# A change to a kernel

A Trainium2 kernel in Tile. Each change is traced through the code before it is run; then its result is given, and at the end why.

## The inputs

The reference program's inputs, by name, type and shape:

~~~text
x: float32 [16, 64, 256]
ctx_1024: float32 [16, 1601, 256]
L0_xattn_Wq: float32 [256, 256]
L0_xattn_bq: float32 [256]
L0_xattn_Wk: float32 [256, 256]
L0_xattn_bk: float32 [256]
L0_xattn_Wv: float32 [256, 256]
L0_xattn_bv: float32 [256]
L0_xattn_Wo: float32 [256, 256]
L0_xattn_bo: float32 [256]
L0_attn_weight_q: float32 [256, 256]
L0_attn_weight_k: float32 [256, 256]
L0_attn_weight_v: float32 [256, 256]
L0_attn_theta: float32 [256]
L0_ffn_in_proj_w: float32 [768, 256]
L0_ffn_in_proj_b: float32 [768]
L0_ffn_out_proj_w: float32 [256, 256]
L0_ffn_out_proj_b: float32 [256]
L0_ffn_ln1_g: float32 [256]
L0_ffn_ln1_b: float32 [256]
L0_ffn_ln2_g: float32 [256]
L0_ffn_ln2_b: float32 [256]
L0_ffn_wg: float32 [256, 8]
L0_ffn_w1: float32 [8, 256, 1024]
L0_ffn_b1: float32 [8, 1024]
L0_ffn_w2: float32 [8, 1024, 256]
L0_ffn_b2: float32 [8, 256]
L1_xattn_norm_w: float32 [256]
L1_xattn_norm_b: float32 [256]
L1_xattn_norm1_w: float32 [256]
L1_xattn_norm1_b: float32 [256]
L1_xattn_Wq: float32 [256, 256]
L1_xattn_bq: float32 [256]
L1_xattn_Wk: float32 [256, 256]
L1_xattn_bk: float32 [256]
L1_xattn_Wv: float32 [256, 256]
L1_xattn_bv: float32 [256]
L1_xattn_Wo: float32 [256, 256]
L1_xattn_bo: float32 [256]
L1_attn_input_weights: float32 [256, 256]
L1_attn_xis: float32 [256]
L1_attn_proj_matrix: float32 [256, 256]
L1_ffn_q_node_w: float32 [15, 256]
L1_ffn_q_node_b: float32 [15]
L1_ffn_q_w1: float32 [16, 256, 64]
L1_ffn_q_b1: float32 [16, 64]
L1_ffn_q_w2: float32 [16, 64, 256]
L1_ffn_q_b2: float32 [16, 256]
L1_ffn_k_node_w: float32 [15, 256]
L1_ffn_k_node_b: float32 [15]
L1_ffn_k_w1: float32 [16, 256, 64]
L1_ffn_k_b1: float32 [16, 64]
L1_ffn_k_w2: float32 [16, 64, 256]
L1_ffn_k_b2: float32 [16, 256]
L1_ffn_v_node_w: float32 [15, 256]
L1_ffn_v_node_b: float32 [15]
L1_ffn_v_w1: float32 [16, 256, 64]
L1_ffn_v_b1: float32 [16, 64]
L1_ffn_v_w2: float32 [16, 64, 256]
L1_ffn_v_b2: float32 [16, 256]
~~~

## The kernel

This version passes the check below. Parts that the changes do not touch are left out, as marked.

~~~python
import math
from contextlib import ExitStack
import concourse.bass as bass
import concourse.tile as tile
from concourse import mybir
from concourse._compat import with_exitstack
from concourse.masks import make_identity
F32 = mybir.dt.float32
I32 = mybir.dt.int32
AF = mybir.ActivationFunctionType
ALU = mybir.AluOpType
AX = mybir.AxisListType
PSUM = bass.MemoryType.PSUM
P = 128
D = 256
B = 16
NQ = 64
NT = B * NQ
NB = NT // P
S = 1601
NC = 13
TAIL = S - 12 * P
SCH = [(0, 512), (512, 512), (1024, 512), (1536, S - 1536)]
PARTS = [(0, 4, 4 * P), (4, 3, 3 * P), (7, 3, 3 * P), (10, 3, S - 10 * P)]
# ... lines 25 to 31 stand in the diff
VALUE_STEPS = (2, 1, 1, 2, 2, 2, 2, 1)
NEG = -3.0e38
MASKED = -1.0e30
EPS = 1e-5
GAMMA = 0.96875
TOP_K = 32
# ... lines 38 to 43 stand in the diff
COLS = {}
_at = 0
for _name, _n in (
# ... lines 47 to 55 left out
ROWS = ("L0_xattn_bo", "mha_bv", "mha_bo", "ln1_g", "ln1_b", "ln2_g", "ln2_b",
        "L1_bq", "L1_bv", "L1_bo", "xis")
NODES = 15
NROWS = len(ROWS) * D + 3 * NODES
@with_exitstack
def perceiver_kernel(
    ctx: ExitStack,
    tc: tile.TileContext,
    x_in: bass.AP,
    mem: bass.AP,
    cols_in: bass.AP,
    rows_in: bass.AP,
    w_x0: bass.AP,
    w_ret: bass.AP,
    w_mha: bass.AP,
    w_gate: bass.AP,
    moe_w1: bass.AP,
# ... lines 73 to 81 left out
):
    nc = tc.nc
    const = ctx.enter_context(tc.tile_pool(name="const", bufs=1))
    small = ctx.enter_context(tc.tile_pool(name="small", bufs=3))
# ... lines 86 to 92 left out
    X = const.tile([P, NB, D], F32, name="X")
# ... lines 94 to 99 left out
    rows = const.tile([P, NROWS], F32, name="rows")
    def col(name, i):
        at, n = COLS[name]
        assert i < n
        return cols[:, at + i : at + i + 1]
    def row(name):
        at = ROWS.index(name) * D
        return rows[:, at : at + D]
# ... lines 108 to 115 left out
    nc.scalar.activation(small.tile([P, 1], F32, name="root"), eps, AF.Sqrt)
# ... lines 117 to 123 left out
    def moments(src, k0, n, scale=1.0, bias=eps):
        st = small.tile([P, NB, 6], F32, name="ln_st", tag="ln_st")
        mv = small.tile([P, NB, 2], F32, name="ln_mv", tag="ln_mv")
# ... lines 127 to 129 left out
        rstd = small.tile([P, NB], F32, name="ln_rstd", tag="ln_rstd")
# ... lines 131 to 134 left out
    def layernorm(dst, src, scale=1.0, bias=eps, halves=HALVES, shared=False):
        for k0, n in halves:
            mv, rstd = moments(src, k0, n, scale, bias)
            if shared:
                off = small.tile([P, NB], F32, name="ln_off", tag="ln_off")
# ... lines 140 to 142 left out
            for k in range(n):
                if shared and k % 2:
                    nc.scalar.activation(
                        dst[:, k0 + k, :], src[:, k0 + k, :], AF.Identity,
                        bias=off[:, k : k + 1], scale=rstd[:, k : k + 1],
# ... lines 148 to 153 left out
    def transposed(src, pool, write, halves=(0, 1)):
# ... lines 155 to 168 left out
    def project_T(pool, w, src, write, halves=(0, 1)):
# ... lines 170 to 208 left out
    order = {mybir.EngineType.PE, mybir.EngineType.DVE, mybir.EngineType.Activation}
    with ExitStack() as ph:
# ... lines 211 to 213 left out
        work = ph.enter_context(tc.tile_pool(name="x0_work", bufs=2))
# ... lines 215 to 220 left out
        xnT = act.tile([P, 2, NT], F32, name="xnT", tag="b")
# ... lines 222 to 224 left out
        def normed_half(half):
            xn = act.tile([P, NB // 2, D], F32, name="xn", tag=f"a{half}")
            k0, n = HALVES[half]
            mv, rstd = moments(X, k0, n)
# ... lines 229 to 266 left out
                    pt = ps_m.tile([P, 512], F32, name="pt", tag="mm")
# ... lines 268 to 275 left out
        def scored_part(k, memTs, sco, c):
# ... lines 277 to 289 left out
            nc.scalar.activation(
                sco[:, n0 : n0 + n], sc[:, 0:n], AF.Identity, bias=qbk[:, k : k + 1],
                scale=1.0 / 16.0,
# ... lines 293 to 328 left out
                pt = ps_m.tile([P, 512], F32, name="pt", tag="mm")
# ... lines 330 to 392 left out
        with tc.manual_schedule(engines=order):
            xn = normed_half(0)
            turned_half(0, xn, (nc.scalar.copy, nc.vector.tensor_copy))
            xn = normed_half(1)
# ... lines 397 to 408 left out
            for k in range(NB):
# ... lines 410 to 418 left out
                next(choice)
                def between():
                    next(last, None)
                def behind():
                    next(choice, None)
# ... lines 424 to 427 left out
                else:
# ... lines 429 to 432 left out
                    outputs(0, lambda k, ps: nc.scalar.copy(taken[:, k : k + 2, :], ps))
                    nc.gpsimd.tensor_tensor(X[:, 0:4, :], X[:, 0:4, :], taken, ALU.add)
                last = gather(k, mems.pop(k), *chosen)
            for _ in last:
# ... lines 437 to 445 left out
    ps_early = early.enter_context(
        tc.tile_pool(name="x1_ps_e", bufs=2, space=PSUM, reuse_waits="tile")
# ... lines 448 to 468 stand in the diff
        mv = small.tile([P, NC, 2], F32, name="m_mv", tag="m_mv")
        nc.gpsimd.memset(mv[:, 12, :], 1.0)
        for c in range(NC):
            m = chunk(c)
            nc.vector.bn_stats(out=st[0:m, c, :], in_=mt[0:m, c, :])
            nc.vector.bn_aggr(out=mv[0:m, c, :], in_=st[0:m, c, :])
            yield
        rstd, nmean = inverse_root(mv[:, :, 1], mv[:, :, 0], NC, "m")
        for c in range(NC):
            m = chunk(c)
            nc.gpsimd.tensor_scalar(
                mt[0:m, c, :], mt[0:m, c, :], nmean[0:m, c : c + 1], rstd[0:m, c : c + 1],
# ... lines 481 to 483 left out
    def turned_mem(mt, mT, pool):
        for part, dc in TURN_STEPS:
            c0, nch, n = PARTS[part]
            pt = pool.tile([P, 512], F32, name="pt", tag="mm")
# ... lines 488 to 494 left out
            nc.scalar.activation(
                mT[:, dc, c0 * P : c0 * P + n], pt[:, 0:n], AF.Identity,
                bias=col("L1_norm_b", dc), scale=col("L1_norm_w", dc),
# ... lines 498 to 501 left out
    def keys(mT, kT, pool):
        for part, oc in KEY_STEPS:
            c0, _, n = PARTS[part]
# ... lines 505 to 545 left out
    def fetch(b):
        mems[b] = load_mem(memp, b)
        return normalise(mems[b])
    def run(steps):
        for _ in steps:
            pass
    for i in range(2):
        kvs_of[i] = x1.enter_context(tc.tile_pool(name=f"x1_kv{i}", bufs=1, reuse_waits="tile"))
    with ExitStack() as ph:
# ... lines 555 to 564 left out
        nc.scalar.activation(decay, diff, AF.Exp, scale=math.log(GAMMA))
# ... lines 566 to 593 left out
        xn = act.tile([P, NB, D], F32, name="xn")
        xnT = act.tile([P, 2, NT], F32, name="xnT")
# ... lines 596 to 640 left out
    with ExitStack() as ph:
        wp = ph.enter_context(tc.tile_pool(name="ff_w", bufs=1, reuse_waits="tile"))
        keep = ph.enter_context(tc.tile_pool(name="ff_keep", bufs=1, reuse_waits="tile"))
        dram = ph.enter_context(
            tc.tile_pool(name="ff_dram", bufs=1, space=bass.MemoryType.DRAM)
# ... lines 646 to 661 left out
        with ExitStack() as sub:
            act = sub.enter_context(tc.tile_pool(name="mha_act", bufs=1, reuse_waits="tile"))
            work = sub.enter_context(tc.tile_pool(name="mha_work", bufs=2, reuse_waits="tile"))
            wp = sub.enter_context(
                tc.tile_pool(name="mha_w", bufs=1, side="right", reuse_waits="tile")
            )
            w = load_square(wp, w_mha, 4, "w_mha")
            ps_e, ps_o = (
                sub.enter_context(
                    tc.tile_pool(name=name, bufs=2, space=PSUM, reuse_waits="tile")
# ... lines 672 to 674 left out
            same = act.tile([P, 8, 16], F32, name="same")
# ... lines 676 to 702 left out
            for gg in range(NB // 2):
                aTs = []
                for par, pool in ((0, ps_e), (1, ps_o)):
# ... lines 706 to 726 left out
                    rs = small.tile([P, 4], F32, name="rs", tag="rs")
# ... lines 728 to 731 left out
                    pt = ps_m.tile([P, 4, P], F32, name="pt", tag="mm")
# ... lines 733 to 758 left out
        def scaled(dst, src, g, then, halves=HALVES):
            for k0, n in halves:
                mv, rstd = moments(src, k0, n)
# ... lines 762 to 777 left out
        with ExitStack() as sub:
            act = sub.enter_context(tc.tile_pool(name="moe_act", bufs=1, reuse_waits="tile"))
            work = sub.enter_context(tc.tile_pool(name="moe_work", bufs=2, reuse_waits="tile"))
            ew = sub.enter_context(tc.tile_pool(name="moe_ew", bufs=2, reuse_waits="tile"))
# ... lines 782 to 789 left out
                b2 = ew.tile([1, D], F32, name="b2", tag="b2")
# ... lines 791 to 803 left out
            before = act.tile([P, P], F32, name="before")
# ... lines 805 to 894 left out
            for queue, (e0, n) in zip((nc.sync, nc.sync), HALVES):
# ... lines 896 to 899 left out
                for one in sent:
                    tc.add_manual_dep(
# ... lines 902 to 905 left out
                        reason="rows of disp",
# ... lines 907 to 910 left out
            for e in range(NE):
                w1, w2, b2 = experts.pop(e) if e in experts else load_expert(e)
# ... lines 913 to 940 left out
        ps_m = x1.enter_context(
            tc.tile_pool(
                name="x1_ps_m", bufs=4, space=PSUM, side="right", reuse_waits="tile"
            )
        )
        act = x1.enter_context(
            tc.tile_pool(name="x1_act", bufs=1, side="right", reuse_waits="tile")
# ... lines 948 to 966 left out
        def turned_queries(half):
            def write(c, half, ps):
                nc.scalar.activation(
                    qnT[:, c, half * 512 : (half + 1) * 512], ps, AF.Identity,
                    bias=col("L1_norm_b", c), scale=col("L1_norm_w", c),
# ... lines 972 to 989 left out
        def returned(k, mv, dst):
            back = qn[:, k, :]
            nc.gpsimd.indirect_dma_start(
                out=back, out_offset=None, in_=done,
                in_offset=bass.IndirectOffsetOnAxis(ap=from_row[:, k : k + 1], axis=0),
# ... lines 995 to 1011 left out
        def root(mv, scale, bias):
            rstd = small.tile([P, 4], F32, name="b_rstd", tag="b_rstd", bufs=2)
# ... lines 1014 to 1017 left out
        with tc.manual_schedule(engines=order):
            for k in range(4):
                returned(k, mvs[0][:, k, :], xa[:, k, :])
            rstd = root(mvs[0], 1.0, eps)
            for k in range(4):
                summed(k, xa[:, k, :], rstd[:, k : k + 1], mvs[1][:, k, :])
            rstd = root(mvs[1], 1.0 + EPS, eps2)
            off = small.tile([P, 4], F32, name="b_off", tag="b_off", bufs=1)
# ... lines 1026 to 1028 left out
            for k in range(4):
                if k % 2:
                    nc.scalar.activation(
                        qn[:, k, :], X[:, k, :], AF.Identity,
                        bias=off[:, k : k + 1], scale=rstd[:, k : k + 1],
# ... lines 1034 to 1047 left out
        ps = ps_m.tile([P, 2, D], F32, name="ps_n", tag="mm")
# ... lines 1049 to 1060 left out
    def second_half():
        rs, _ = inverse_root(mvs[2][:, :, 1], mvs[2][:, :, 0], 4, "c")
        mv = mvs[0]
# ... lines 1064 to 1068 left out
        rs, off = inverse_root(mv[:, :, 1], mv[:, :, 0], 4, "c", 1.0 + EPS, EPS * EPS)
# ... lines 1070 to 1085 left out
    slots_in, slots_out = (
# ... lines 1087 to 1095 left out
    home = {}
# ... lines 1097 to 1114 left out
    def first_homes():
# ... lines 1116 to 1137 left out
        before = misc[:, 122:250]
# ... lines 1139 to 1143 left out
        for at, base in ((896, 0), (944, -1)):
# ... lines 1145 to 1172 left out
        for f in range(3):
            at = COLS["qkv"[f] + "_b1"][0]
            for s in range(2):
                nc.sync.dma_start(
                    out=home["M"][16 * f + s : 16 * (f + 1) : 2, 3072:3136],
                    in_=cols_in[s * 64 : (s + 1) * 64, at : at + 8].rearrange("h m -> m h"),
                )
    def misc_of(name):
        misc = home["C"][:, 3072:3328]
        if name == "nodes":
            return misc[:, 0:90].rearrange("p (c n) -> p c n", c=2)
# ... lines 1184 to 1192 stand in the diff
        return home["M"][:, 2048:3072] if i == 3 else home["V1"][:, 0:1024]
    def by_tokens(place):
# ... lines 1195 to 1201 stand in the diff
            nc.vector.bn_stats(out=st[:, k, :], in_=src[:, k, :])
# ... lines 1203 to 1214 stand in the diff
            pt = ps_m.tile([P, 512], F32, name="pt4", tag="mm")
            for j in range(4):
                nc.tensor.transpose(
                    pt[:, j * P : (j + 1) * P], src[:, j, c * P : (c + 1) * P], ident
# ... lines 1219 to 1230 left out
                        stop=(dc == 1),
                    )
            write(k, ps)
    def after_attention(h):
        k0 = h * 4
        Xh = X[:, k0 : k0 + 4, :]
        b0, b1, b2, b3 = (block_of(i) for i in ((0, 1, 2, 3) if h == 0 else (1, 2, 3, 4)))
        wrf = home["A"][:, 2048:3072].rearrange("p (n c o) -> p n c o", n=2, c=2)
        iwT, gT = wrf[:, 0, :, :], wrf[:, 1, :, :]
        nab = home["A"][:, 3072:3328]
        wfT = spare_rows[:, 0:512].rearrange("p (c o) -> p c o", c=2)
        oh, on, onT = by_tokens(b0), by_tokens(b1), by_features(b2)
        nc.sync.dma_start(
            out=oh,
# ... lines 1245 to 1248 left out
        def rates(dst, src, sq, n):
            for rc in range(2):
                rcs = slice(rc * P, (rc + 1) * P)
                pf = ps_m.tile([P, 512], F32, name="pf", tag="mm")
                for dc in range(2):
                    nc.tensor.matmul(
                        pf[:, 0:n], lhsT=gT[:, dc, rcs], rhs=src[:, dc, :],
                        start=(dc == 0), stop=False,
                    )
                for dc in range(2):
                    nc.tensor.matmul(
                        pf[:, 0:n], lhsT=nab[:, rcs], rhs=sq[:, dc, :],
                        start=False, stop=(dc == 1),
                    )
                nc.scalar.activation(dst[:, rc, :], pf[:, 0:n], AF.Exp, bias=col("xis", rc))
                yield
        if h == 0:
            nc.gpsimd.tensor_tensor(
                gT, gT, row("xis").unsqueeze(1).to_broadcast([P, 2, D]), ALU.mult
            )
            nc.gpsimd.tensor_tensor(nab, row("xis"), row("xis"), ALU.mult)
            nc.gpsimd.tensor_scalar(nab, nab, -0.5, None, ALU.mult)
# ... lines 1271 to 1317 stand in the diff
            for dc in range(2):
                nc.tensor.matmul(
                    ps[:, k, :],
                    lhsT=xnT[:, dc, k * P : (k + 1) * P],
# ... lines 1322 to 1328 left out
        at = spare_rows[:, at0 + 180 : at0 + 360].rearrange("p (k n) -> p k n", n=NODES)
        cur = spare_rows[:, at0 + 360 : at0 + 372]
        bit = spare_rows[:, at0 + 372 : at0 + 384]
        nc.vector.tensor_tensor(
            way.rearrange("p (k f) n -> p k (f n)", f=3), ps,
            rows[:, len(ROWS) * D :].unsqueeze(1).to_broadcast([P, 4, n3]), ALU.add,
# ... lines 1335 to 1339 left out
        for _ in range(3):
            nc.vector.tensor_tensor(
                at, misc_of("node").unsqueeze(1).to_broadcast(wide),
                cur.unsqueeze(2).to_broadcast(wide), ALU.is_equal,
            )
            nc.vector.tensor_tensor(at, at, way, ALU.mult)
            nc.vector.reduce_sum(out=bit, in_=at, axis=AX.X)
            nc.vector.tensor_scalar(cur, cur, 2.0, 1.0, ALU.mult, ALU.add)
            nc.vector.tensor_tensor(cur, cur, bit, ALU.add)
# ... lines 1349 to 1355 stand in the diff
        parts = part.rearrange("p (i l) -> p i l", l=LEAVES)
        by_block = [P, 4, 48]
        upto, under, of_net, nos, steps = (
# ... lines 1359 to 1361 left out
        free = spare_rows[:, 1024 + h * 384 + 180 : 1024 + h * 384 + 360]
        rank, slot, far = (free[:, a : a + 12] for a in (0, 12, 24))
        nc.vector.tensor_tensor(
            oh, misc_of("leaf").unsqueeze(1).to_broadcast([P, 12, LEAVES]),
            leaf.unsqueeze(2).to_broadcast([P, 12, LEAVES]), ALU.is_equal,
# ... lines 1367 to 1374 left out
        nc.tensor.matmul(pr, lhsT=misc_of("before"), rhs=oh4, start=True, stop=False)
        for k in range(1, 4):
            nc.tensor.matmul(
                pr[:, k:4, :], lhsT=ones,
                rhs=oh4[:, k - 1 : k, :].to_broadcast([P, 4 - k, 48]),
# ... lines 1380 to 1382 left out
        n7, over = free[0:48, 36:43], free[0:48, 43:44]
        nc.vector.tensor_tensor(n7, steps, pn[0:48, 0:1].to_broadcast([48, 7]), ALU.is_lt)
        nc.vector.reduce_sum(out=over, in_=n7, axis=AX.X)
# ... lines 1386 to 1388 left out
        nc.tensor.matmul(
            pf, lhsT=over.to_broadcast([48, P]), rhs=under, start=True, stop=True
        )
        nc.vector.tensor_tensor(part.rearrange("p (k n) -> p k n", k=4), oh4, pr, ALU.mult)
        nc.vector.reduce_sum(out=rank, in_=parts, axis=AX.X)
        yield
        ends = free[0:48, 44:52]
        nc.vector.tensor_tensor(ends, nos, pe[0:48, 0:1].to_broadcast([48, 8]), ALU.is_ge)
        first = free[0:48, 148:149]
        nc.vector.tensor_tensor(first, pe[0:48, 0:1], over, ALU.subtract)
        has = free[0:48, 149:157]
        nc.vector.tensor_tensor(has, nos, first.to_broadcast([48, 8]), ALU.is_ge)
        nc.vector.tensor_tensor(has, has, ends, ALU.subtract)
        ends3 = part[0:48, 0:24].rearrange("p (f n) -> p f n", f=3)
        nc.vector.tensor_tensor(
            ends3, ends.unsqueeze(1).to_broadcast([48, 3, 8]),
            of_net.unsqueeze(2).to_broadcast([48, 3, 8]), ALU.mult,
        )
        has3 = free[0:48, 52:76].rearrange("p (f n) -> p f n", f=3)
        nc.vector.tensor_tensor(
            has3, has.unsqueeze(1).to_broadcast([48, 3, 8]),
            of_net.unsqueeze(2).to_broadcast([48, 3, 8]), ALU.mult,
        )
        pl = ps_m.tile([P, 24], F32, name="ps_c5", tag="mm")
        nc.tensor.matmul(
            pl[0:1, :], lhsT=ones[0:48, 0:1], rhs=ends3, start=True, stop=True
        )
        nc.vector.tensor_tensor(
            part.rearrange("p (k n) -> p k n", k=4), oh4,
            pf.unsqueeze(1).to_broadcast(by_block), ALU.mult,
        )
        nc.vector.reduce_sum(out=far, in_=parts, axis=AX.X)
        nc.vector.tensor_tensor(far, far, leaf, ALU.subtract)
        nc.vector.tensor_scalar(far, far, 15.0, 64.0, ALU.add, ALU.mult)
        nc.vector.scalar_tensor_tensor(far, rank, 64.0, far, ALU.is_ge, ALU.mult)
        nc.vector.scalar_tensor_tensor(slot, leaf, 64.0, rank, ALU.mult, ALU.add)
# ... lines 1425 to 1442 stand in the diff
        nc.vector.tensor_copy(over_leaf[h], ends24)
        pb = ps_m.tile([P, 24], F32, name="ps_c6", tag="mm")
        for side in range(2):
            nc.tensor.matmul(
# ... lines 1447 to 1452 stand in the diff
    with ExitStack() as ph:
        work = ph.enter_context(tc.tile_pool(name="x1_work", bufs=2, reuse_waits="tile"))
        ps_s = ph.enter_context(
            tc.tile_pool(name="x1_ps_s", bufs=1, space=PSUM, reuse_waits="tile")
        )
        def score(b, oc, part, kT):
            c0, nch, n = PARTS[part]
            scs = [ps_s.tile([P, 512], F32, name=f"sc{j}", tag=f"sc{j}") for j in range(4)]
            for j in range(4):
                rs = slice(32 * j, 32 * j + 32)
                nc.tensor.matmul(
                    scs[j][:, 0:n],
                    lhsT=qh[rs, oc, b, :, :],
                    rhs=kT[rs, oc, c0 * P : c0 * P + n],
# ... lines 1467 to 1470 left out
        def negmax(j, oc, part, sc, nmax):
            n = PARTS[part][2]
            nm = nmax[:, oc * 4 + j, part : part + 1]
            nc.vector.reduce_max(out=nm, in_=sc[:, 0:n], axis=AX.X, negate=True)
            return nm
        def exponent(j, oc, part, sc, nm, tot):
            n = PARTS[part][2]
            blk = oc * 4 + j
            aj = work.tile([P, 512], F32, name="a", tag=f"a{j}", bufs=2)
            nc.scalar.activation(
                aj[:, 0:n], sc[:, 0:n], AF.Exp, bias=nm, accum_out=tot[:, blk, part : part + 1]
# ... lines 1482 to 1488 left out
                pt = ps_m.tile([P, 512], F32, name="pt", tag="mm")
# ... lines 1490 to 1516 left out
        def collect(b, pos, nmax, tot, places):
# ... lines 1518 to 1527 left out
                both = work.tile([P, 2, 8, 16], F32, name="both", tag="both", bufs=1)
# ... lines 1529 to 1536 left out
            for a0 in range(0, NPART, 2):
# ... lines 1538 to 1543 left out
                for h in range(2):
                    sl = slice(h * NQ, (h + 1) * NQ)
# ... lines 1546 to 1554 left out
            for h in range(2):
                sl = slice(h * NQ, (h + 1) * NQ)
# ... lines 1557 to 1571 left out
        with tc.manual_schedule(engines=order):
            for u in range(len(units) + 1):
# ... lines 1574 to 1577 left out
                if now is not None and now[1:] == (0, 0):
# ... lines 1579 to 1595 left out
                    if b == B - 2:
                        first_homes()
                        late = after_attention(0)
# ... lines 1599 to 1607 left out
                if now is not None:
                    b, part, oc = now
                    kT, _, _, nmax, tot = state[b]
# ... lines 1611 to 1640 left out
                if u > 0:
                    last = units[u - 1]
                    _, v, last_pos, last_nmax, last_tot = state[last[0]]
                    weigh(last[2], last[1], aTs, v, last_pos)
                next(made_v, None)
# ... lines 1646 to 1652 left out
    with ExitStack() as ph:
        work = ph.enter_context(tc.tile_pool(name="ft_work", bufs=2, reuse_waits="tile"))
        ps_f = ph.enter_context(tc.tile_pool(name="ft_ps", bufs=4, space=PSUM, reuse_waits="tile"))
        kT1, v1 = new_kv(1)
        home["K1"] = kT1.rearrange("p c s -> p (c s)")
        home["V1"] = v1.rearrange("p c d -> p (c d)")
        load_fff(2, None, home["K1"])
        places = [by_tokens(home[name][:, 2048:3072]) for name in ("M2", "K0", "V0", "K1")]
# ... lines 1661 to 1665 left out
        amid = work.tile([P, 768], F32, name="amid", bufs=1)
        sm = amid[:, 0:256].rearrange("p (k t) -> p k t", t=NQ)
        aT = amid[:, 256:768].rearrange("p (k t) -> p k t", t=P)
        probs = w_x[:, 2, :, :].rearrange("p c o -> p (c o)").rearrange("p (k t) -> p k t", t=P)
        v = home["V1"][:, 1024:3072].rearrange("p (k d) -> p k d", d=D)
        back_of = (
# ... lines 1672 to 1679 stand in the diff
                in_=slots_in[h][f][c * 512 : (c + 1) * 512, :].rearrange("(m p) d -> p m d", p=P),
            ).ins
            for one in scattered[h, f]:
                tc.add_manual_dep(
                    read, one.name,
                    mybir.DependencyInfo(mybir.DependencyClass.Sync, mybir.DependencyReason.DATA),
                    reason="rows of slots_in",
                )
            y = filled[h, f, c] = places[(h + 3 * f + c) % 4]
            if c < 2:
                biases = fff_b2[f].rearrange("(m s) o -> s m o", s=2)
                for side in range(2):
                    nc.sync.dma_start(
# ... lines 1693 to 1699 stand in the diff
                skip_runtime_bounds_check_because="a count of at most 16, cut to 15",
            )
            first = fff_w1[f].rearrange("(c p) (l h) -> p c l h", p=P, h=WIDTH)
            second = fff_w2[f].rearrange("(l h) o -> l h o", h=WIDTH)
            at = (h + f) % 2
            for i in range(8):
                one = bass.ds(numbers[i], 1)
                sl = slice(i % 2 * 64, (i % 2 + 1) * 64)
                nc.sync.dma_start(
                    out=dealt1[at][:, i, :].rearrange("p (c h) -> p c h", c=2),
                    in_=first[:, :, one, :].rearrange("p c l h -> p c (l h)"),
                )
                nc.sync.dma_start(
# ... lines 1713 to 1721 stand in the diff
            xsT = work.tile([P, 2, 512], F32, name="xsT", tag="xsT")
            for dc in range(2):
                pt = ps_f.tile([P, 512], F32, name="pt4", tag="mm")
                for j in range(4):
# ... lines 1726 to 1732 stand in the diff
                for dc in range(2):
                    for side in range(2):
                        i = j * 2 + side
                        at = (c * 8 + i) * WIDTH
                        nc.tensor.matmul(
                            ps[side * 64 : (side + 1) * 64, j, :],
# ... lines 1739 to 1742 left out
                            rhs=xsT[:, dc, i * 64 : (i + 1) * 64],
# ... lines 1744 to 1746 left out
            hT = row(("L1_bq", "L1_bv")[(f + c) % 2]).rearrange("p (j t) -> p j t", j=4)
            if c < 2:
                for j in range(4):
                    nc.scalar.activation(
                        hT[:, j, :], ps[:, j, :], AF.Relu, bias=col("qkv"[f] + "_b1", c * 4 + j)
                    )
            else:
                b1 = over_b1[h][:, f * 8 : (f + 1) * 8].rearrange("p (j s) -> p j s", s=2)
                for side in range(2):
                    sl = slice(side * 64, (side + 1) * 64)
                    nc.vector.tensor_tensor(
                        hT[sl, :, :], ps[sl, :, :],
                        b1[sl, :, side : side + 1].to_broadcast([64, 4, 64]), ALU.add,
                    )
                nc.scalar.activation(hT, hT, AF.Relu)
            yield
            y = filled.pop((h, f, c))
# ... lines 1764 to 1769 stand in the diff
                            ps[sl, j - j0, :],
                            lhsT=hT[sl, j, :],
                            rhs=(
# ... lines 1773 to 1783 stand in the diff
            )
            yield
        def back(h, f):
            for k in range(4):
                nc.gpsimd.indirect_dma_start(
                    out=back_of[f][:, k, :] if f < 2 else v[:, h * 4 + k, :], out_offset=None,
                    in_=slots_out[h][f],
                    in_offset=bass.IndirectOffsetOnAxis(
                        ap=to_rows[h][:, 3 * k + f : 3 * k + f + 1], axis=0
                    ),
                )
        def turned_back(h, f):
            turned_half(back_of[f], lambda c, pt: nc.scalar.copy(
                (qT, kT)[f][:, c, h * 512 : (h + 1) * 512], pt
            ))
        def attended(h):
            k0 = h * 4
            ps = ps_f.tile([P, 4, NQ], F32, name="ps_s", tag="mm")
            for j in range(4):
                for hh in range(2):
                    t0 = (k0 + j) * P + hh * NQ
                    for oc in range(2):
                        nc.tensor.matmul(
                            ps[hh * NQ : (hh + 1) * NQ, j, :],
                            lhsT=qT[:, oc, t0 : t0 + NQ],
                            rhs=kT[:, oc, t0 : t0 + NQ],
                            start=(oc == 0),
                            stop=(oc == 1),
                        )
            mx = small.tile([P, 4], F32, name="mx4", tag="mx4")
            nc.vector.reduce_max(out=mx, in_=ps, axis=AX.X)
            nc.vector.tensor_tensor(
                sm, ps, mx.unsqueeze(2).to_broadcast([P, 4, NQ]), ALU.subtract
            )
            yield
            for hh in range(2):
                hs = slice(hh * NQ, (hh + 1) * NQ)
                nc.scalar.activation(probs[hs, :, hs], sm[hs, :, :], AF.Exp, scale=1.0 / 16.0)
            rs = small.tile([P, 4], F32, name="rs4", tag="rs4")
            nc.vector.reduce_sum(out=rs, in_=probs, axis=AX.X)
            nc.vector.reciprocal(rs, rs)
            yield
            pt = ps_f.tile([P, 4, P], F32, name="pt", tag="mm")
            for j in range(4):
                nc.tensor.transpose(pt[:, j, :], probs[:, j, :], ident)
            nc.vector.tensor_copy(aT, pt)
            yield
            y = places[h + 1]
            for j in range(4):
                k = k0 + j
                ps = ps_f.tile([P, D], F32, name="ps_f", tag="mm")
                nc.tensor.matmul(ps, lhsT=aT[:, j, :], rhs=v[:, k, :], start=True, stop=True)
                nc.vector.scalar_tensor_tensor(
                    y[:, j, :], ps, rs[:, j : j + 1], X[:, k, :], ALU.mult, ALU.add
                )
# ... lines 1839 to 1871 stand in the diff
        return np.reshape(v, (-1, P)).T
    in_b = i["L0_ffn_in_proj_b"]
    vectors = {
# ... lines 1875 to 1883 left out
    broadcast = {
# ... lines 1885 to 1887 left out
        "L1_bq": i["L1_xattn_bq"], "L1_bv": i["L1_xattn_bv"], "L1_bo": i["L1_xattn_bo"],
# ... lines 1889 to 1891 left out
    return {
        "x": np.reshape(i["x"], (NT, D)),
        "mem": i["ctx_1024"],
        "cols": np.concatenate([by_partition(vectors[n]) for n in COLS], axis=1),
        "rows": np.concatenate(
# ... lines 1897 to 1922 left out
def kernel(**inputs):
# ... lines 1924 to 1928 left out
    for name, a in _laid_out({k: np.asarray(v) for k, v in inputs.items()}).items():
        a = np.ascontiguousarray(a)
        arrays[f"in_{name}_dram"] = a
        args.append(
            nc.dram_tensor(
# ... lines 1934 to 1936 left out
    args.append(nc.dram_tensor("out_0_dram", (NT, D), F32, kind="ExternalOutput").ap())
# ... lines 1938 to 1941 left out
~~~

## The check

Each version is built for the chip and then run in the instruction-level simulator with its race detector on. The run must end, and the outputs must be finite and agree with the reference within bounds. A version can fail by a data race, a semaphore race, a deadlock, NaN or inf, wrong values, a read of memory that it has not written, or a refusal by the build. The simulator fills memory that was never written with NaN and refuses most reads of bytes that still belong to an earlier tile. Tile gives a tile its slot at its first write; tiles of one tag take their slots in the order in which the code first writes them, while other ready work may be reordered; a deadlock over slots is found when the kernel is built.

## Change 1, to the kernel above

~~~diff
--- before.py
+++ after.py
@@ -25,7 +25,7 @@
 NPART = len(PARTS)
 KEY_STEPS = ((1, 0), (3, 0), (3, 1), (1, 1), (2, 0), (2, 1), (0, 0), (0, 1))
 TURN_STEPS = ((1, 0), (1, 1), (3, 0), (3, 1), (2, 0), (2, 1), (0, 0), (0, 1))
-LATE_STEPS = {0: 3, 1: 2, 2: 1, 3: 3, 5: 1, 6: 2, 7: 3, 9: 1, 10: 2, 11: 3, 12: 1, 13: 2}
+LATE_STEPS = {0: 2, 1: 2, 2: 1, 3: 1, 4: 1, 5: 2, 7: 1, 8: 1, 9: 1, 10: 1, 11: 2, 13: 1, 14: 1, 15: 2}
 NORM_STEPS = (0, 2, 0, 1, 4, 4, 5, 0)
 FRONT_STEPS = (1, 1, 1, 0, 1, 2, 1, 1)
 BEHIND = 2000
@@ -38,6 +38,7 @@
 NE = 8
 CAP = NT // NE
 FF = 1024
+FILL = (0, 0, 1, 5, 0, 0, 0, 1, 1, 5, 0, 0, 1, 1, 1, 1, 1, 1)
 WIDTH = 64
 LEAVES = 16
 NSLOT = LEAVES * 64 + 8 * 64
@@ -448,21 +449,22 @@
     )
     w_x = load_square(wp, w_x1, 4, "w_x")
     wq, wk, wv, wo = (w_x[:, i, :, :] for i in range(4))
-    def inverse_root(variance, mean, n, tag, scale=1.0, bias=EPS):
+    def inverse_root(variance, mean, n, tag, scale=1.0, bias=EPS, engine=None):
+        engine = engine or nc.gpsimd
         var = small.tile([P, n], F32, name=f"{tag}_var", tag=f"{tag}_var", bufs=2)
-        nc.gpsimd.tensor_scalar(var, variance, scale, bias, ALU.mult, ALU.add)
+        engine.tensor_scalar(var, variance, scale, bias, ALU.mult, ALU.add)
         rstd = small.tile([P, n], F32, name=f"{tag}_rstd", tag=f"{tag}_rstd", bufs=2)
-        nc.gpsimd.tensor_scalar(
+        engine.tensor_scalar(
             rstd.bitcast(I32), var.bitcast(I32), -0.5, float(0x5F3759DF), ALU.mult, ALU.add
         )
         sq = small.tile([P, n], F32, name=f"{tag}_sq", tag=f"{tag}_sq", bufs=2)
         for _ in range(3):
-            nc.gpsimd.tensor_tensor(sq, rstd, rstd, ALU.mult)
-            nc.gpsimd.tensor_tensor(sq, sq, var, ALU.mult)
-            nc.gpsimd.tensor_scalar(sq, sq, -0.5, 1.5, ALU.mult, ALU.add)
-            nc.gpsimd.tensor_tensor(rstd, rstd, sq, ALU.mult)
+            engine.tensor_tensor(sq, rstd, rstd, ALU.mult)
+            engine.tensor_tensor(sq, sq, var, ALU.mult)
+            engine.tensor_scalar(sq, sq, -0.5, 1.5, ALU.mult, ALU.add)
+            engine.tensor_tensor(rstd, rstd, sq, ALU.mult)
         nmean = small.tile([P, n], F32, name=f"{tag}_nmean", tag=f"{tag}_nmean", bufs=2)
-        nc.gpsimd.tensor_scalar(nmean, mean, -1.0, None, ALU.mult)
+        engine.tensor_scalar(nmean, mean, -1.0, None, ALU.mult)
         return rstd, nmean
     def normalise(mt):
         st = small.tile([P, NC, 6], F32, name="m_st", tag="m_st")
@@ -1184,9 +1186,6 @@
         return {
             "node": misc[:, 90:105], "leaf": misc[:, 106:122], "before": misc[:, 122:250],
         }[name]
-    def pause(n):
-        for _ in range(n):
-            yield
     def block_of(i):
         if i < 3:
             return home["C"][:, i * 1024 : (i + 1) * 1024]
@@ -1195,7 +1194,7 @@
         return place.rearrange("p (k d) -> p k d", d=D)
     def by_features(place):
         return place.rearrange("p (c t) -> p c t", c=2)
-    def norm_steps(dst, src):
+    def norm_steps(dst, src, fast):
         st = small.tile([P, 4, 6], F32, name="c_st", tag="c_st", bufs=1)
         mv = small.tile([P, 4, 2], F32, name="c_mv", tag="c_mv", bufs=1)
         for k in range(4):
@@ -1203,12 +1202,22 @@
             nc.vector.bn_aggr(out=mv[:, k, :], in_=st[:, k, :])
             if k == 1:
                 yield
-        rs, off = inverse_root(mv[:, :, 1], mv[:, :, 0], 4, "c")
+        engine = nc.vector if fast else nc.gpsimd
+        rs, off = inverse_root(mv[:, :, 1], mv[:, :, 0], 4, "c", engine=engine)
+        if fast:
+            shift = small.tile([P, 4], F32, name="c_shift", tag="b_off", bufs=1)
+            nc.vector.tensor_tensor(shift, off, rs, ALU.mult)
         for k in range(4):
-            nc.gpsimd.tensor_scalar(
-                dst[:, k, :], src[:, k, :], off[:, k : k + 1], rs[:, k : k + 1],
-                ALU.add, ALU.mult,
-            )
+            if fast and k % 2:
+                nc.scalar.activation(
+                    dst[:, k, :], src[:, k, :], AF.Identity,
+                    bias=shift[:, k : k + 1], scale=rs[:, k : k + 1],
+                )
+            else:
+                engine.tensor_scalar(
+                    dst[:, k, :], src[:, k, :], off[:, k : k + 1], rs[:, k : k + 1],
+                    ALU.add, ALU.mult,
+                )
         yield
     def turned_half(src, write):
         for c in range(2):
@@ -1271,47 +1280,42 @@
             sq_w = b2[:, 0:512].rearrange("p (c o) -> p c o", c=2)
             nc.gpsimd.tensor_tensor(sq_w, iwT, iwT, ALU.mult)
             yield
-        yield from pause(3 * h)
-        yield from norm_steps(on, oh)
+        yield from norm_steps(on, oh, h)
         nc.gpsimd.tensor_tensor(
             oh, oh, row("L1_bo").unsqueeze(1).to_broadcast([P, 4, D]), ALU.add
         )
         nc.gpsimd.tensor_tensor(Xh, Xh, oh, ALU.add)
         if h == 0:
             yield from rates(wfT, iwT, sq_w, D)
-        else:
-            yield from pause(5)
         turned_half(on, lambda c, pt: nc.scalar.activation(
             onT[:, c, :], pt, AF.Identity,
             bias=col("L1_norm1_b", c), scale=col("L1_norm1_w", c),
         ))
         yield
-        yield from pause(h)
         by_pairs(wo, onT, lambda k, ps: nc.vector.tensor_tensor(
             Xh[:, k : k + 2, :], Xh[:, k : k + 2, :], ps, ALU.add
         ))
         yield
         xn, xnT, sq, fT = by_tokens(b1), by_features(b3), by_features(b0), by_features(b2)
-        yield from norm_steps(xn, Xh)
-        yield from pause(5 * h)
+        yield from norm_steps(xn, Xh, h)
         def squared(c, pt):
+            if h:
+                nc.vector.tensor_copy(xnT[:, c, :], pt)
+                nc.scalar.activation(sq[:, c, :], pt, AF.Square)
+                return
             nc.scalar.copy(xnT[:, c, :], pt)
             nc.gpsimd.tensor_tensor(sq[:, c, :], xnT[:, c, :], xnT[:, c, :], ALU.mult)
         turned_half(xn, squared)
         yield
-        yield from pause(2 * h)
         yield from rates(fT, xnT, sq, 512)
-        yield from pause(h)
         by_pairs(wfT, fT, lambda k, ps: nc.vector.scalar_tensor_tensor(
             Xh[:, k : k + 2, :], ps, 1.0 / 256.0, Xh[:, k : k + 2, :], ALU.mult, ALU.add
         ))
         yield
         xn, xnT = by_tokens(b1), by_features(b0)
-        yield from norm_steps(xn, Xh)
-        yield from pause(5 * h)
+        yield from norm_steps(xn, Xh, h)
         turned_half(xn, lambda c, pt: nc.scalar.copy(xnT[:, c, :], pt))
         yield
-        yield from pause(h)
         n3 = 3 * NODES
         ps = ps_m.tile([P, 4, n3], F32, name="ps_t2", tag="mm")
         for k in range(4):
@@ -1349,7 +1353,19 @@
             yield
         nc.vector.tensor_scalar(cur, cur, -float(NODES), None, ALU.add)
         yield from placed(h, cur, xn)
-    to_rows, over_leaf, over_b1, scattered = {}, {}, {}, {}
+    to_rows, rows_of, over_leaf, over_b1, over_has, scattered = {}, {}, {}, {}, {}, {}
+    def scatter(h, f):
+        sent = scattered[h, f] = []
+        for k in range(4):
+            sent.append(nc.gpsimd.indirect_dma_start(
+                out=slots_in[h][f],
+                out_offset=bass.IndirectOffsetOnAxis(
+                    ap=to_rows[h][:, 3 * k + f : 3 * k + f + 1], axis=0
+                ),
+                in_=rows_of[h][:, k, :], in_offset=None,
+            ).ins)
+            for other in sent[:-1]:
+                tc.declare_no_dep(sent[-1], other, reason="rows of slots_in")
     def placed(h, leaf, xn):
         oh = spare_rows[:, 512:704].rearrange("p (i l) -> p i l", l=LEAVES)
         part = spare_rows[:, 704:896]
@@ -1425,18 +1441,7 @@
         nc.vector.tensor_tensor(slot, slot, far, ALU.add)
         to_rows[h] = small.tile([P, 12], I32, name="to_row", tag=f"to_row{h}", bufs=1)
         nc.vector.tensor_copy(to_rows[h], slot)
-        for f in range(3):
-            sent = scattered[h, f] = []
-            for k in range(4):
-                sent.append(nc.gpsimd.indirect_dma_start(
-                    out=slots_in[h][f],
-                    out_offset=bass.IndirectOffsetOnAxis(
-                        ap=to_rows[h][:, 3 * k + f : 3 * k + f + 1], axis=0
-                    ),
-                    in_=xn[:, k, :], in_offset=None,
-                ).ins)
-                for other in sent[:-1]:
-                    tc.declare_no_dep(sent[-1], other, reason="rows of slots_in")
+        rows_of[h] = xn
         ends24 = free[0:1, 76:100]
         nc.vector.tensor_scalar(ends24, pl[0:1, :], float(LEAVES - 1), None, ALU.min)
         over_leaf[h] = free[0:1, 100:124].bitcast(I32)
@@ -1447,6 +1452,7 @@
                 pb[side * 64 : (side + 1) * 64, :], lhsT=home["M"][0:48, 3072:3136], rhs=has3,
                 start=True, stop=True,
             )
+        over_has[h] = has3
         over_b1[h] = free[:, 124:148]
         nc.vector.tensor_copy(over_b1[h], pb)
         yield
@@ -1672,8 +1678,9 @@
             by_tokens(home["C"][:, 0:1024]),
             by_tokens(w_x[:, 0:2, :, :].rearrange("p n c o -> p (n c o)")),
         )
+        leaf_b2 = home["V1"][0:48, 3072:3328]
         arrived, filled = {}, {}
-        def fetch_third(h, f, c):
+        def fetch(h, f, c):
             xs = arrived[h, f, c] = work.tile([P, 4, D], F32, name="xs", tag="xs", bufs=3)
             read = nc.sync.dma_start(
                 out=xs,
@@ -1693,7 +1700,7 @@
                         out=y[side * 64 : (side + 1) * 64, :, :],
                         in_=biases[side, c * 4 : (c + 1) * 4, :].partition_broadcast(64),
                     )
-                return
+        def deal(h, f):
             _, numbers = nc.values_load_multi_w_load_instructions(
                 over_leaf[h][0:1, f * 8 : (f + 1) * 8], engines=[mybir.EngineType.SP],
                 min_val=0, max_val=LEAVES - 1,
@@ -1713,9 +1720,6 @@
                     out=dealt2[at][sl, i // 2, :],
                     in_=second[one, :, :].rearrange("l h o -> (l h) o"),
                 )
-                nc.sync.dma_start(
-                    out=y[sl, i // 2, :], in_=fff_b2[f][one, :].to_broadcast([64, D])
-                )
         def third(h, f, c):
             xs = arrived.pop((h, f, c))
             at_of = (h + f) % 2
@@ -1726,7 +1730,7 @@
                     nc.tensor.transpose(
                         pt[:, j * P : (j + 1) * P], xs[:, j, dc * P : (dc + 1) * P], ident
                     )
-                (nc.vector.tensor_copy if dc else nc.scalar.copy)(xsT[:, dc, :], pt)
+                (nc.vector.tensor_copy if dc and h else nc.scalar.copy)(xsT[:, dc, :], pt)
             yield
             ps = ps_f.tile([P, 4, WIDTH], F32, name="ps_h", tag="mm")
             for j in range(4):
@@ -1764,6 +1768,15 @@
             for j0 in (0, 2):
                 ps = ps_f.tile([P, 2, D], F32, name="ps_y", tag="mm")
                 for j in (j0, j0 + 1):
+                    for side in range(2 if c == 2 else 0):
+                        nc.tensor.matmul(
+                            ps[side * 64 : (side + 1) * 64, j - j0, :],
+                            lhsT=over_has[h][:, f, j * 2 + side : j * 2 + side + 1]
+                            .to_broadcast([48, 64]),
+                            rhs=leaf_b2,
+                            start=True,
+                            stop=False,
+                        )
                     for side in range(2):
                         sl = slice(side * 64, (side + 1) * 64)
                         nc.tensor.matmul(
@@ -1773,11 +1786,14 @@
                                 fw2[f][sl, c * 4 + j, :] if c < 2
                                 else dealt2[at_of][sl, j, :]
                             ),
-                            start=True,
+                            start=(c < 2),
                             stop=True,
                         )
                 part = y[:, j0 : j0 + 2, :]
-                nc.vector.tensor_tensor(part, ps, part, ALU.add)
+                if c < 2:
+                    nc.vector.tensor_tensor(part, ps, part, ALU.add)
+                else:
+                    nc.scalar.copy(part, ps)
             nc.sync.dma_start(
                 out=slots_out[h][f][c * 512 : (c + 1) * 512, :].rearrange("(m p) d -> p m d", p=P),
                 in_=y,
@@ -1839,33 +1855,55 @@
                 nc.sync.dma_start(out=out[k * P : (k + 1) * P, :], in_=y[:, j, :])
                 if j % 2:
                     yield
+        THIRDS = [(h, f, c) for h in range(2) for f in range(3) for c in range(3)]
         def networks(h):
-            thirds = [(h, f, c) for f in range(3) for c in range(3)]
-            for i, (_, f, c) in enumerate(thirds):
-                if i + 2 < len(thirds):
-                    fetch_third(*thirds[i + 2])
+            for i in range(9 * h, 9 * (h + 1)):
+                _, f, c = THIRDS[i]
+                if i + 2 < 9 * (h + 1):
+                    fetch(*THIRDS[i + 2])
                 yield from third(h, f, c)
                 if c == 2:
                     back(h, f)
+                    if f == 0:
+                        deal(h, 2)
                 if c == 1 and f > 0:
                     turned_back(h, f - 1)
                     yield
-            yield from attended(h)
-        with tc.manual_schedule(engines=order):
-            for c in range(2):
-                fetch_third(0, 0, c)
-            work_of = networks(0)
+        everyone = order | {mybir.EngineType.Pool, mybir.EngineType.SP}
+        with tc.manual_schedule(engines=everyone):
+            nc.sync.dma_start(out=leaf_b2, in_=fff_b2.rearrange("f l o -> (f l) o"))
             for _ in joining:
-                next(work_of)
+                next(late, None)
+            run(late)
             nc.gpsimd.memset(probs, 0.0)
             qT = act.tile([P, 2, NT], F32, name="qT", tag="a")
             kT = act.tile([P, 2, NT], F32, name="kT", tag="b")
-            for _ in after_attention(1):
-                next(work_of, None)
+            scatter(0, 0)
+            chain = after_attention(1)
+            next(chain)
+            next(chain)
             for c in range(2):
-                fetch_third(1, 0, c)
-            run(work_of)
+                fetch(0, 0, c)
+            for f in range(2):
+                deal(0, f)
+                scatter(0, f + 1)
+            first = networks(0)
+            for n in FILL:
+                for _ in range(n):
+                    next(first)
+                next(chain)
+            run(chain)
+            scatter(1, 0)
+            run(first)
+            for f in range(1, 3):
+                scatter(1, f)
+            for c in range(2):
+                fetch(1, 0, c)
+            for f in range(2):
+                deal(1, f)
+            run(attended(0))
             run(networks(1))
+            run(attended(1))
 def _laid_out(i):
     import numpy as np
     def by_partition(v):
~~~

### Trace

1. Hunks in order.
 - `LATE_STEPS` changes from a sum of 24 to a sum of 19.
 - `FILL` is new, 18 entries summing to 19.
 - `inverse_root` takes an engine.
 - `pause` goes.
 - `norm_steps` gains `fast`, with a `c_shift` tile on tag `b_off`, VectorE arithmetic and ScalarE Identity for odd k.
 - `after_attention` loses its pauses, and for h = 1 `squared` reads PSUM on VectorE and ScalarE.
 - The scatters leave `placed` for `scatter(h, f)`, which reads `rows_of[h]`. `over_has` keeps `has3`.
 - `leaf_b2` is put at `home["V1"][0:48, 3072:3328]`.
 - `fetch` loses the dealing part, now `deal`, and the leaf bias DMA goes, replaced by a matmul on `leaf_b2`.
 - The ending is rewritten: `networks` loses `attended`, and the order of scatters, fetches, deals, `chain` and `attended` is new.

2. `inverse_root` with `nc.vector`. The tiles are `[P, 4]` fp32, and the bitcast operands go through the ordinary `tensor_scalar`. All operands start at partition 0 in SBUF, so the quadrant warning on VectorE pairs does not arise. `c_shift` is `[P, 4]` on tag `b_off` with `bufs=1`, the same shape as `off` in the earlier phase, whose readers are all emitted before. With `fast`, `shift = off * rs` is minus mean times rstd, so `rs*x + shift` equals `(x + off)*rs`. This agrees.

3. Does `squared` for h = 1 race on PSUM? `nc.vector.tensor_copy(xnT[:, c, :], pt)` and `nc.scalar.activation(sq[:, c, :], pt, AF.Square)` both read one bank. The Trainium skill's PSUM page counts reads against reads as a collision, but Tile serialises two engines on one bank of a tensor. Both outputs are SBUF. Closed.

4. Generator lengths. `next(chain)` has no default, so running out would raise. Visible yields for h = 1:
 - `norm_steps` 2, turned 1, `wo` 1;
 - `norm_steps` 2, turned 1, `rates` 2, `wfT` 1;
 - `norm_steps` 2, turned 1;
 - tree loop 3, `placed` 2.
 The total is 18, plus any in left-out lines. The demand is 2 + 18 = 20. The unseen lines decide whether two more exist; the old `LATE_STEPS` sum of 24 against 21 visible for h = 0 fits that. `networks(0)` yields 9*3 + 2 = 29, and 19 are asked for. No failure can be rested on this.

5. Moved read: `scatter` reads `in_=rows_of[h][:, k, :]`. Which bytes are these for h = 0? `placed(h, cur, xn)` sets `rows_of[h] = xn`, and the last binding is `xn, xnT = by_tokens(b1), by_features(b0)`. With h = 0 the blocks are `(0, 1, 2, 3)`, so `b1` is `block_of(1)` = `home["C"][:, 1024:2048]`.

6. Who writes `home["C"][:, 1024:2048]` next? For h = 1 the tuple is `(1, 2, 3, 4)`, so `b0` is `block_of(1)`, the same 1024 columns. `oh, on, onT = by_tokens(b0), ...` is followed at once by `nc.sync.dma_start(out=oh, ...`, ahead of any visible yield. `norm_steps(on, oh, h)` must already have `oh` loaded for k = 0 and 1 before its first yield.

7. The order in the ending, by hand:
 - `run(late)` finishes h = 0 and leaves the normalised rows in block 1.
 - `scatter(0, 0)` emits four indirect DMAs from block 1, which is right.
 - The first `next(chain)` emits the DMA into `oh` = block 1. Tile orders it after the reads of `scatter(0, 0)`.
 - The second `next(chain)` finishes k = 2, 3 and the normalisation into `on` (block 2).
 - `fetch(0, 0, 0)`, `fetch(0, 0, 1)` and `deal(0, 0)` follow.
 - `scatter(0, 1)` reads block 1, which now holds the attention rows of tokens 512 to 1023.
 - `deal(0, 1)` follows, then `scatter(0, 2)` reads the same wrong rows.
 All these accesses are of one tile, so Tile tracks them in program order: there is no race, only the later contents. The row numbers in `to_rows[0]` stay those of half 0.

8. Effect: `slots_in[0][1]` and `slots_in[0][2]` receive unnormalised rows of the other half. The second and third networks, which give `kT` and `v` for half 0, work on finite wrong inputs. `attended(0)` then puts wrong outputs in half the tokens. This holds on every schedule.

9. Does `scatter(1, 1)` and `scatter(1, 2)` suffer likewise? `rows_of[1]` is block 2, `C[2048:3072]`. After `run(chain)` the visible writers in `home["C"]` are `back_of` at `C[:, 0:1024]`; part of the `back_of` tuple (1672 on) is left out. Nothing printed touches block 2.

10. Fetch against `attended`. `fetch(1, 0, 0)` sets `y = places[(1 + 0 + 0) % 4]` = `places[1]`, and for c = 0 loads the biases there. Then `run(attended(0))` takes `y = places[h + 1]` = `places[1]` and writes all four `y[:, j, :]`. `networks(1)` later does `nc.vector.tensor_tensor(part, ps, part, ALU.add)` for (1, 0, 0) on that place, adding the half-0 output instead of the biases. The old order emitted this fetch after `chain`, whose many steps (23 pauses among them) drove `work_of` through `attended(0)`. So this is a second wrong value, for the first third of half 1.

11. Leaf bias matmul. `lhsT` is `[48, 64]` broadcast and `rhs` is `leaf_b2` `[48, 256]`, both from partition 0. `leaf_b2` is loaded at the head of the block as `(f l)` rows, 3*16 = 48, and `has3` is masked by `of_net`. Output sides are 64 partitions each, so they lie in distinct quadrants. The bias matmul opens with `start=True`, the other adds with `start=False`, and each j closes before the next opens. `v` takes V1 columns 1024 to 3071 and `block_of(4)` columns 0 to 1023, so 3072 to 3327 are free of both. `has3` sits in a region indexed by h. Closed.

12. `deal` slots: `at` = 0, 1, then 0 for (0, 2) after third (0, 0, 2); then 1 and 0 for h = 1 after `run(first)`, and 1 for (1, 2) after (1, 0, 2). Each overwrite follows its last reader. `xs` has three buffers and at most three live, so no slot cycle shows with SP and Pool held to program order.

13. Weighing. Two certain overwrites are found: block 1 before `scatter(0, 1)` and `scatter(0, 2)`, and `places[1]` between `fetch(1, 0, 0)` and its use. Both are ordered by Tile, both give finite data, and neither stops the run. The unseen yield count is a lesser risk. The forecast is finite outputs far from the reference, met first through the late scatters of half 0.

Verdict before the run: it gives wrong values (chance of passing: 3 in 100).

### Result

The version failed with a data race.

~~~text
PsumBankConflict: PSUM bank conflict (core 0): PE WRITE(ps_y_14875) and the earlier PE WRITE(ps_y_14875) both use PSUM bank 3, partitions 64-95, and nothing orders them: the earlier instruction is PE instruction #6736 and engine PE is only synchronized with PE instructions through #6734. PSUM collision: two Tensor Engine matmuls from different row tiles (stationary operands at SBUF partitions 0 and 64, tiling mode 64x64) write the same PSUM bank quadrant (partitions 64-127 and 64-127) without ordering. The PE array runs different row tiles of one tiling mode concurrently; on trn2 this is NRT error 1004 (PSUM_COLLISION) at 4 or more fp32 columns per matmul and silently wrong sums at 1-2 columns.
Prior Instruction I-14877 :  PE Matmult out=[dt.float32@ps_y_14875_set+32768:[[512, 64], [1, 256]]] in=[dt.float32@v_14395_set+3072:[[3328, 48], [1, 256]], dt.float32@rows_65_set+1257:[[2861, 48], [0, 64]]] start_tensor_calc=True stop_tensor_calc=False tile_size=(64, 64) tile_position=(0, 64) 
Current Instruction I-14879 :  PE Matmult wait:S[DMAHW6_49]>=272 out=[dt.float32@ps_y_14875_set+32768:[[512, 64], [1, 256]]] in=[dt.float32@wide_14397_set+263168:[[4096, 64], [1, 256]], dt.float32@rows_65_set+184896:[[2861, 64], [1, 64]]] start_tensor_calc=False stop_tensor_calc=True tile_size=(64, 64) tile_position=(64, 64) 
~~~

## Trying a fix

Two TensorE writes meet in bank 3. I-14877 is the leaf bias matmul: its operands start at partition 0, tile position (0, 64), output `ps[64:128, 0, :]`. I-14879 adds `hT[64:128]` times `dealt2`, tile position (64, 64), at the same place. The first is PE #6736, and PE is synchronized only through #6734. The added loop `range(2 if c == 2 else 0)` set this off; step 11 compared only the output quadrants. Side 0 keeps row tile 0 throughout. The repair parts the row tiles by bank: the bias gets its own PSUM tile, is copied to `part`, and `ps` is added. A second copy of the operands at partition 64 would need more layout. The overwrites of steps 7 and 10 are real too, so their readers move ahead.

~~~diff
--- before.py
+++ after.py
@@ -1767,15 +1767,20 @@
             y = filled.pop((h, f, c))
             for j0 in (0, 2):
+                part = y[:, j0 : j0 + 2, :]
+                if c == 2:
+                    pb = ps_f.tile([P, 2, D], F32, name="ps_b", tag="mm")
+                    for j in (j0, j0 + 1):
+                        for side in range(2):
+                            nc.tensor.matmul(
+                                pb[side * 64 : (side + 1) * 64, j - j0, :],
+                                lhsT=over_has[h][:, f, j * 2 + side : j * 2 + side + 1]
+                                .to_broadcast([48, 64]),
+                                rhs=leaf_b2,
+                                start=True,
+                                stop=True,
+                            )
+                    nc.scalar.copy(part, pb)
                 ps = ps_f.tile([P, 2, D], F32, name="ps_y", tag="mm")
                 for j in (j0, j0 + 1):
-                    for side in range(2 if c == 2 else 0):
-                        nc.tensor.matmul(
-                            ps[side * 64 : (side + 1) * 64, j - j0, :],
-                            lhsT=over_has[h][:, f, j * 2 + side : j * 2 + side + 1]
-                            .to_broadcast([48, 64]),
-                            rhs=leaf_b2,
-                            start=True,
-                            stop=False,
-                        )
                     for side in range(2):
                         sl = slice(side * 64, (side + 1) * 64)
@@ -1787,12 +1792,8 @@
                                 else dealt2[at_of][sl, j, :]
                             ),
-                            start=(c < 2),
+                            start=True,
                             stop=True,
                         )
-                part = y[:, j0 : j0 + 2, :]
-                if c < 2:
-                    nc.vector.tensor_tensor(part, ps, part, ALU.add)
-                else:
-                    nc.scalar.copy(part, ps)
+                nc.vector.tensor_tensor(part, ps, part, ALU.add)
             nc.sync.dma_start(
                 out=slots_out[h][f][c * 512 : (c + 1) * 512, :].rearrange("(m p) d -> p m d", p=P),
@@ -1879,5 +1880,6 @@
             qT = act.tile([P, 2, NT], F32, name="qT", tag="a")
             kT = act.tile([P, 2, NT], F32, name="kT", tag="b")
-            scatter(0, 0)
+            for f in range(3):
+                scatter(0, f)
             chain = after_attention(1)
             next(chain)
@@ -1887,5 +1889,4 @@
             for f in range(2):
                 deal(0, f)
-                scatter(0, f + 1)
             first = networks(0)
             for n in FILL:
@@ -1898,9 +1899,9 @@
             for f in range(1, 3):
                 scatter(1, f)
+            run(attended(0))
             for c in range(2):
                 fetch(1, 0, c)
             for f in range(2):
                 deal(1, f)
-            run(attended(0))
             run(networks(1))
             run(attended(1))
~~~

Each of these PSUM tiles now gets one row tile per quadrant, and ScalarE and VectorE order bias and sum through `part`. The four `mm` slots suffice: at most two of these tiles are live, and each reader precedes the next reuse in program order. All scatters of half 0 read block 1 before `oh` replaces it, and `attended(0)` leaves `places[1]` before the new biases arrive. Left-out lines, such as the homes of the dealt weights, may still hide an overwrite. Chance of passing: 80 in 100.

The patched version passed the check.

The pass confirms the separate bias bank together with the reordered scatters and `attended(0)`; no run tested one hunk alone, and the patched version was not run on a chip. The patch cures the fault and keeps the bias as a matmul. It gives up accumulating the bias in PSUM, adding a VectorE add and another `mm` tile per `j0` where `c == 2`, and gives up spacing the scatters of half 0 between the deals and delaying `attended(0)` behind the early fetches of half 1. Readers move ahead only for the overwrite of block 1; at `places[1]` it is the overwriting `attended(0)` that moves ahead of the fetch.

## Why change 1 failed

The deciding rule is in the message and in the Trainium skill's PSUM page: different row tiles of one tiling mode may run at once, and software must order their writes to one bank and quadrant. PE queue order does not, and Tile adds nothing beyond that order between two TensorE accesses to one bank of one tile. Before the change, each region of `ps_y` was written by one matmul, from one row tile.

The failing form harms a chip: the page measured error 1004 at four or more columns.

The trace in hindsight. Step 11 went wrong. It closed on "Output sides are 64 partitions each, so they lie in distinct quadrants", which compares side 0 with side 1 and never bias with data on the same side. The contraction starts were set down for the bias alone; the start of `hT[sl, j, :]` on side 1 was not put beside them. Step 9 is wrong in a detail: it calls part of the `back_of` tuple left out, but the diff prints both of its entries, and neither touches block 2.

Step 13 therefore ranked wrong values first. The two overwrites of steps 7 and 10 follow from the printed lines, but no run shows them: the first run stopped at the bank conflict, and the patched version has neither, since the scatters of half 0 come before `chain` and `attended(0)` before the fetches of half 1.

To carry over. When a matmul is added whose output shares a PSUM bank and quadrant with that of another matmul, whether or not it accumulates onto the same bytes, compare the SBUF start partitions and contraction sizes of both: different row tiles of one tiling mode on one bank and quadrant are not ordered by the PE queue.
